# Graph convolution, linear attention and expert-mixture layer over 12,500 nodes

A Trainium2 kernel in raw Bass, and a series of changes to it. Each change is traced through the code, then its result is given.

The first block loads weights and edges, lets gpsimd build constants and zero `table_d`, and counts edges per group of 125 source rows with one-hot matmuls. The second block runs 25 turns of 4 tiles: layer norm, projections and the attention sums in `kv_sum`, while rank matmuls give the first half of the edges their slots and gpsimd scatters edge records into `table_d`. The third block applies attention and the feed-forward part and scatters the second half of the edges; the fourth walks 104 groups of the table, gathers support rows and adds one-hot products into `acc_flat`; the fifth runs the experts. Inside a block, counted semaphores order the engines, some of them preloaded by the sync engine's `sem_inc` calls. Between blocks the streams join: the second block's first matmul reads `base`, which the vector engine wrote, with no wait of its own.

## The inputs

The reference program's inputs, by name, type and shape:

~~~text
x: float32 [12500, 256]
src: int32 [200000]
dst: int32 [200000]
edge_weight: float32 [200000]
L0_gnn_weight: float32 [256, 256]
L0_mix_Wq: float32 [256, 256]
L0_mix_bq: float32 [256]
L0_mix_Wk: float32 [256, 256]
L0_mix_bk: float32 [256]
L0_mix_Wv: float32 [256, 256]
L0_mix_bv: float32 [256]
L0_mix_Wo: float32 [256, 256]
L0_mix_bo: float32 [256]
L0_mix_W1: float32 [256, 1024]
L0_mix_b1: float32 [1024]
L0_mix_W2: float32 [1024, 256]
L0_mix_b2: float32 [256]
L0_mix_ln1_g: float32 [256]
L0_mix_ln1_b: float32 [256]
L0_mix_ln2_g: float32 [256]
L0_mix_ln2_b: float32 [256]
L0_ffn_sW1: float32 [256, 256]
L0_ffn_sb1: float32 [256]
L0_ffn_sW2: float32 [256, 128]
L0_ffn_sb2: float32 [128]
L0_ffn_sW3: float32 [128, 256]
L0_ffn_sb3: float32 [256]
L0_ffn_eW1: float32 [4, 256, 128]
L0_ffn_eb1: float32 [4, 128]
L0_ffn_eW2: float32 [4, 128, 64]
L0_ffn_eb2: float32 [4, 64]
L0_ffn_eW3: float32 [4, 64, 256]
L0_ffn_eb3: float32 [4, 256]
L0_ffn_gW: float32 [256, 4]
L0_ffn_gb: float32 [4]
~~~

## The kernel

This version passes the check below. Parts that the changes do not touch are left out, as marked.

~~~python
from contextlib import ExitStack
import concourse.bass as bass
from concourse import mybir
ALU = mybir.AluOpType
ACT = mybir.ActivationFunctionType
AX = mybir.AxisListType
F32, BF16, I32 = mybir.dt.float32, mybir.dt.bfloat16, mybir.dt.int32
N, D, E = 12500, 256, 200000
T = 125
NT = N // T
P = 128
H2 = D // P
HEADS, DH = 8, 32
HPH = P // DH
RW = 3
FF = 1024
FC = FF // P
NE, EH2 = 4, 64
COLS = E // T
STREAMS = 4
SC = COLS // STREAMS
BODY = 4
TURNS = NT // BODY
RANKS = SC // (2 * TURNS)
HALF = RANKS // 2
BATCH = HALF * STREAMS
CH = 16
GROUPS = -(-((E + NT * (P - 1)) // P) // (2 * CH)) * 2
CHUNKS = GROUPS * CH
CPP = 16
CPART = CHUNKS // CPP
GROUP = CH * P
SLOTS = (GROUPS + 1) * GROUP
assert RANKS * 2 * TURNS == SC and SC * STREAMS == COLS and COLS * T == E and CPP * CPART == CHUNKS and CPART <= T
ZEROS = GROUP * RW // 2
LN_EPS = 1e-5
A_STEPS, B_STEPS, B_FRONT, E_STEPS, E_FRONT = 68, 80, 10, 46, 20
KVW = P + HPH
class Steps:
    def __init__(self, engine, sem, base=0):
        self.engine, self.sem, self.base, self.n = engine, sem, base, 0
    def then(self, instruction):
        self.n += 1
        instruction.then_inc(self.sem, 1)
        self.engine.wait_ge(self.sem, self.base + self.n)
def build(nc, x, src, dst, edge_weight, Wg, Wq, bq, Wk, bk, Wv, bv, Wo, bo, W1, b1, W2, b2, g1, be1, g2, be2,
          sW1, sb1, sW2, sb2, sW3, sb3, eW1, eb1, eW2, eb2, eW3, eb3, gW, gb, out):
    ctx = ExitStack()
    with ctx:
        def sb(name, shape, dt=F32):
            return ctx.enter_context(nc.sbuf_tensor(name, shape, dt))
        def sem(name):
            return ctx.enter_context(nc.semaphore(name))
        def sems(name, n):
            return [sem(f"{name}{i}") for i in range(n)]
        banks = [ctx.enter_context(nc.psum_tensor(f"bank{i}", [P, 512], F32)) for i in range(8)]
        support_d = nc.dram_tensor("support_rows", [N, D], F32, kind="Internal").ap()
        xn_d = nc.dram_tensor("xn_rows", [N, D], F32, kind="Internal").ap()
        q_d = nc.dram_tensor("q_phi", [NT, P, H2 * T], F32, kind="Internal").ap()
        table_d = nc.dram_tensor("edge_table", [SLOTS, RW], F32, kind="Internal").ap()
        binof_d = nc.dram_tensor("chunk_offsets", [CHUNKS], I32, kind="Internal").ap()
# ... lines 62 to 90 left out
        WORK = 54 * 1024 // 4
# ... lines 92 to 126 left out
        ring = [carve([T, BATCH, RW]) for _ in range(2)]
        ln, ln2 = carve([T, 16]), carve([T, 16])
        spread_top = top[0]
        qT = [carve([P, H2 * T]) for _ in range(2)]
# ... lines 131 to 162 left out
        PAIRS = CH // 2
        gate = sem("gate")
        loads, made, pool_step, edges_in = sem("loads"), sem("made"), sem("pool_step"), sem("edges_in")
        dve_step, hist_hot, hist_mm = sem("dve_step"), sem("hist_hot"), sem("hist_mm")
        base_made, bins_out, bins_in = sem("base_made"), sem("bins_out"), sem("bins_in")
        hot_made, rank_ps, rank_read, rank_next = sem("hot_made"), sem("rank_ps"), sem("rank_read"), sem("rank_next")
        rank_step, addr_made, ring_made, pool_go = sem("rank_step"), sem("addr_made"), sem("ring_made"), sem("pool_go")
        scattered = sems("scattered", 2)
        x_in = sems("x_in", BODY)
        x_used, a_step, xn_made, xT_ps, xnT_made = (sem(n) for n in ("x_used", "a_step", "xn_made", "xT_ps", "xnT_made"))
# ... lines 173 to 177 left out
        mix_in = sems("mix_in", BODY)
        sums_open, kvb_made, mix_used, b_step = sem("sums_open"), sem("kvb_made"), sem("mix_used"), sem("b_step")
        at_ps, at_made, atT_ps, atT_made, wo_ps, r1_made, x1_made, x1T_ps, x1T_made, h_ps, h_made, ff_ps, ff_read = (
            sem(n) for n in ("at_ps", "at_made", "atT_ps", "atT_made", "wo_ps", "r1_made", "x1_made", "x1T_ps",
                             "x1T_made", "h_ps", "h_made", "ff_ps", "ff_read"))
        var1_made, std1_made, var2_made, std2_made = (sem(n) for n in ("var1_made", "std1_made", "var2_made", "std2_made"))
        recs_in, landed = sems("recs_in", 2), sems("landed", 4)
        recs_used, gidx_made, onehot_made, pair_ps, acc_step = (sem(n) for n in (
# ... lines 186 to 192 left out
        def moments(steps, dve, source, stats):
            steps.then(dve.bn_stats(stats[:, 0:6], source))
            dve.sem_inc(gate, 1)
            steps.then(dve.bn_aggr(stats[:, 6:8], stats[:, 0:6]))
# ... lines 197 to 213 left out
        blocks += [(ew1[:, :, e, :], eW1[e].rearrange("(h p) n -> p h n", p=P)) for e in range(NE)]
        broadcasts = [(rows[n][:, :], d.partition_broadcast(T)) for n, d in
                      (("bkr", bk), ("bvr", bv), ("bor", bo), ("g1r", g1), ("be1r", be1), ("b2r", b2), ("g2r", g2),
                       ("be2r", be2), ("sb3r", sb3))] + [(gbr[:, :], gb.partition_broadcast(T))]
        n_loads = len(columns) + len(blocks) + len(broadcasts)
        with nc.Block() as block:
            @block.sync
            def _(sp):
                for a, d in ((src_i, src), (dst_i, dst), (wgt, edge_weight)):
                    sp.dma_start(a, d.rearrange("(p c) -> p c", p=T)).then_inc(edges_in, 16)
                for a, d in blocks + broadcasts:
                    sp.dma_start(a, d).then_inc(loads, 16)
                with nc.allow_non_contiguous_dma(reason="bias columns, once"):
                    for a, d in columns:
                        sp.dma_start(a, d).then_inc(loads, 16)
                for s, n in ((rank_next, 2), (x_used, 2), (sup_read, 1), (kv_read, 1), (kv_added, 1),
                             (stored[2], 48), (stored[3], 48), (mix_used, 2), (ff_read, 1), (recs_used, 1),
                             (pair_ps, PAIRS), (acc_step, 5), (l3_read, 1), (gate_read, 1),
                             (out_stored[0], 16), (out_stored[1], 16)):
                    sp.sem_inc(s, n)
                sp.wait_ge(loads, 16 * n_loads)
                sp.wait_ge(base_made, 1)
                sp.dma_start(binof_d.rearrange("(p c) -> p c", p=CPART), bin_i).then_inc(bins_out, 16)
                sp.wait_ge(bins_out, 16)
            @block.gpsimd
            def _(pool):
                pool.iota(iota_i, pattern=[[1, P]], base=0, channel_multiplier=0).then_inc(made, 1)
                pool.iota(chunk_i, pattern=[[1, CPP]], base=0, channel_multiplier=CPP).then_inc(made, 1)
                pool.iota(iota_n[:, :], pattern=[[1, T]], base=0, channel_multiplier=0,
                          allow_small_or_imprecise_dtypes=True).then_inc(pool_step, 1)
                pool.memset(zeros, 0.0).then_inc(made, 1)
                pool.memset(kvb[:, :, :], 0.0).then_inc(made, 1)
                pool.memset(ident[:, :], 0.0).then_inc(pool_step, 1)
                pool.memset(ones_b[:, :], 1.0).then_inc(pool_step, 1)
                pool.memset(ones_f[:, :], 1.0).then_inc(pool_step, 1)
                pool.memset(zero_b[:, :], 0.0).then_inc(pool_step, 1)
                pool.memset(tiebreak[:, :, :], 1.0).then_inc(pool_step, 1)
                pool.memset(eps[:, 0:1], LN_EPS).then_inc(pool_step, 1)
                pool.memset(eps[:, 1:2], -0.5).then_inc(pool_step, 1)
                pool.wait_ge(pool_step, 8)
                pool.affine_select(out=ident[:, :], in_=ident[:, :], compare_op=ALU.not_equal, fill=1.0, base=0,
                                   pattern=[[-1, P]], channel_multiplier=1).then_inc(pool_step, 1)
                pool.affine_select(out=before[:, :], in_=ones_b[:, 0:T], compare_op=ALU.is_gt, fill=0.0, base=0,
                                   pattern=[[1, T]], channel_multiplier=-1).then_inc(pool_step, 1)
                pool.affine_select(out=upto[:, :], in_=ones_b[:, 0:T], compare_op=ALU.is_ge, fill=0.0, base=0,
                                   pattern=[[-1, T]], channel_multiplier=1).then_inc(pool_step, 1)
                pool.affine_select(out=tiebreak[:, :, :], in_=tiebreak[:, :, :], compare_op=ALU.is_gt, fill=0.0,
                                   base=0, pattern=[[1, NE], [-1, NE]], channel_multiplier=0).then_inc(pool_step, 1)
                pool.wait_ge(made, 4)
                table_rows = table_d.rearrange("(p c) w -> p (c w)", p=GROUPS + 1)
                for k in range(2):
                    pool.dma_start(table_rows[:, k * ZEROS:(k + 1) * ZEROS], zeros).then_inc(scattered[k], 16)
                pool.wait_ge(pool_step, 12)
                for k in range(2):
                    pool.wait_ge(scattered[k], 16)
            MAGIC = 12582912.0
            @block.vector
            def _(dve):
                s = Steps(dve, dve_step)
                dve.wait_ge(edges_in, 48)
                dve.wait_ge(made, 2)
                s.then(dve.tensor_copy(srcf, src_i))
                s.then(dve.tensor_scalar(grp, srcf, -float(T // 2), 1.0 / T, ALU.add, ALU.mult))
                s.then(dve.tensor_scalar(grp, grp, MAGIC, None, ALU.add))
                s.then(dve.tensor_scalar(grp, grp, -MAGIC, None, ALU.add))
                s.then(dve.tensor_copy(grp_b, grp))
                s.then(dve.tensor_copy(iota_b[:, :], iota_i[:, 0:NT]))
                groups = grp_b.rearrange("p (k r) -> p k r", k=STREAMS)
                numbers = iota_b[:, :].unsqueeze(1).to_broadcast([T, STREAMS, NT])
                with dve.Fori(0, SC // 2) as i:
                    for h in range(2):
                        dve.wait_ge(hist_mm, 2 * i + h + 1)
                        dve.tensor_tensor(hot[h], groups[:, :, bass.ds(2 * i + h, 1)].to_broadcast([T, STREAMS, NT]),
                                          numbers, ALU.is_equal).then_inc(hist_hot, 1)
                dve.wait_ge(hist_mm, SC + 2)
                counts = banks[7][0:T, 0:STREAMS * NT].rearrange("p (k b) -> p k b", k=STREAMS)
                s.then(dve.tensor_copy(hist, counts))
                s.then(dve.tensor_reduce(total, hist.rearrange("p k b -> p b k"), AX.X, ALU.add))
                s.then(dve.tensor_scalar(chunks_i, total, float(P - 1), None, ALU.add))
                s.then(dve.tensor_scalar(chunks_i, chunks_i, 7, None, ALU.logical_shift_right))
                s.then(dve.tensor_copy(chunks_f, chunks_i))
                s.then(dve.memset(nothing, 0.0))
                s.then(dve.tensor_tensor_scan(cum, chunks_f, nothing, 0.0, ALU.add, ALU.add))
                s.then(dve.tensor_tensor(first, cum, chunks_f, ALU.subtract))
                s.then(dve.tensor_scalar(base[:, 0, :], first, float(P), None, ALU.mult))
                for k in range(1, STREAMS):
                    s.then(dve.tensor_tensor(base[:, k, :], base[:, k - 1, :], hist[:, k - 1, :], ALU.add))
                s.then(dve.tensor_copy(chunk_f, chunk_i))
                for q in range(CPP):
                    s.then(dve.tensor_scalar(ended[0:CPART], cum[0:CPART], chunk_f[:, q:q + 1], None, ALU.is_le))
                    s.then(dve.tensor_reduce(bin_f[:, q:q + 1], ended[0:CPART], AX.X, ALU.add))
                s.then(dve.tensor_scalar(bin_f, bin_f, float(NT - 1), float(D), ALU.min, ALU.mult))
                dve.tensor_copy(bin_i, bin_f).then_inc(base_made, 1)
                s.then(dve.tensor_scalar(grp, grp, -float(T), None, ALU.mult))
                s.then(dve.tensor_tensor(rec[:, :, 1], srcf, grp, ALU.add))
                s.then(dve.tensor_copy(rec[:, :, 0], dst_i))
                s.then(dve.tensor_copy(rec[:, :, 2], wgt))
            @block.tensor
            def _(pe):
                counts = banks[7][:, 0:STREAMS * NT]
                pe.sem_inc(hist_mm, 2)
                pe.wait_ge(pool_step, 12)
                pe.wait_ge(hist_hot, 1)
                pe.matmul(counts, zero_b[:, :], hot[0].rearrange("p k b -> p (k b)"), start=True, stop=False,
                          skip_group_check=True)
                with pe.Fori(0, SC // 2) as i:
                    for h in range(2):
                        pe.wait_ge(hist_hot, 2 * i + h + 1)
                        pe.matmul(counts, ones_b[:, :], hot[h].rearrange("p k b -> p (k b)"), start=False, stop=False,
                                  skip_group_check=True).then_inc(hist_mm, 1)
        ranks = banks[0][0:T, 0:STREAMS * NT]
        groups = grp_b.rearrange("p (k r) -> p k r", k=STREAMS)
        records = rec.rearrange("p (k r) w -> p k r w", k=STREAMS)
        def rank_hot(dve, r, h):
            dve.wait_ge(rank_next, r + 1)
            dve.tensor_tensor(hot[h], groups[:, :, bass.ds(r, 1)].to_broadcast([T, STREAMS, NT]),
                              iota_b[:, :].unsqueeze(1).to_broadcast([T, STREAMS, NT]), ALU.is_equal).then_inc(hot_made, 1)
        def rank_sum(dve, r, u):
            dve.wait_ge(rank_ps, r + 1)
            dve.tensor_tensor(prod, ranks.rearrange("p (k b) -> p k b", k=STREAMS), hot[u % 2],
                              ALU.mult).then_inc(rank_read, 1)
            dve.wait_ge(rank_read, r + 1)
            dve.tensor_reduce(slot_f[:, u * STREAMS:(u + 1) * STREAMS], prod, AX.X, ALU.add).then_inc(rank_step, 1)
        def rank_before(pe, r, h):
            pe.wait_ge(hot_made, r + 1)
            pe.matmul(ranks, before[:, :], hot[h].rearrange("p k b -> p (k b)"), start=False, stop=False,
                      skip_group_check=True).then_inc(rank_ps, 1)
        def rank_advance(pe, r, h):
            pe.wait_ge(rank_read, r + 1)
            pe.matmul(ranks, upto[:, :], hot[h].rearrange("p k b -> p (k b)"), start=False, stop=False,
                      skip_group_check=True).then_inc(rank_next, 1)
        def addresses(dve, turn, b, s):
            dve.wait_ge(rank_step, RANKS * turn + HALF * (b + 1))
            s.then(dve.tensor_copy(slot_i, slot_f))
            s.then(dve.tensor_scalar(slot_t, slot_i, P - 1, 4, ALU.bitwise_and, ALU.logical_shift_left))
            s.then(dve.scalar_tensor_tensor(slot_t, slot_i, -GROUP, slot_t, ALU.bitwise_and, ALU.bitwise_or))
            s.then(dve.tensor_scalar(slot_i, slot_i, 7, CH - 1, ALU.logical_shift_right, ALU.bitwise_and))
            dve.wait_ge(scattered[b], 16 * BATCH * turn + 16)
            dve.tensor_tensor(addr[b], slot_i, slot_t, ALU.bitwise_or).then_inc(addr_made, 1)
        def ring_records(act, turn, b):
            act.wait_ge(scattered[b], 16 * BATCH * turn + 16)
            act.sem_inc(gate, 1)
            act.copy(ring[b].rearrange("p (u k) w -> p k u w", u=HALF),
                     records[:, :, bass.ds(RANKS * turn + HALF * b, HALF), :]).then_inc(ring_made, 1)
        def scatter(pool, turn, b):
            pool.wait_ge(addr_made, 2 * turn + b + 1)
            pool.wait_ge(ring_made, 2 * turn + b + 1)
            pool.sem_inc(pool_go, 1)
            for c in range(BATCH):
                pool.indirect_dma_start(table_d, bass.IndirectOffsetOnAxis(addr[b][:, c:c + 1], 0), ring[b][:, c, :],
                                        None).then_inc(scattered[b], 16)
        kv_sum = [banks[1][:, 0:P + 1], banks[2][:, 0:P + 1]]
        with nc.Block() as block:
            @block.sync
            def _(sp):
                with sp.Fori(0, TURNS) as i:
                    for j in range(BODY):
                        sp.wait_ge(x_used, BODY * i + j + 1)
                        sp.dma_start(xt[j % 2], x[bass.ds((BODY * i + j) * T, T), :]).then_inc(x_in[j], 16)
            @block.gpsimd
            def _(pool):
                with pool.Fori(0, TURNS) as i:
                    for b in range(2):
                        scatter(pool, i, b)
            @block.tensor
            def _(pe):
                pe.matmul(ranks, ones_f[0:1, 0:T], base[0:1, :, :].rearrange("p k b -> p (k b)"), start=True,
                          stop=False, skip_group_check=True)
                for f in range(H2):
                    mm = pe.matmul(kv_sum[f], zero_b[:, :], hot[0].rearrange("p k b -> p (k b)")[:, 0:P + 1],
                                   start=True, stop=False, skip_group_check=True)
                mm.then_inc(sums_open, 1)
                with pe.Fori(0, TURNS) as i:
                    for j in range(BODY):
                        t, r = BODY * i + j, RANKS * i + 2 * j
                        rank_before(pe, r, 0)
                        pe.wait_ge(xn_made, t + 1)
                        for f in range(H2):
                            mm = pe.transpose(banks[3][:, f * T:(f + 1) * T], xn[j % 2][:, f * P:(f + 1) * P],
                                              ident[0:T, 0:T])
                        mm.then_inc(xT_ps, 1)
                        rank_advance(pe, r, 0)
                        pe.wait_ge(xnT_made, t + 1)
                        pe.wait_ge(kv_read, t + 1)
                        pe.wait_ge(sup_read, t + 1)
                        for n, w in enumerate((wk, wv)):
                            for f in range(H2):
                                mm = pe.matmul(banks[5][0:T, n * D:(n + 1) * D], xnT[:, f * T:(f + 1) * T], w[:, f, :],
                                               start=f == 0, stop=f == H2 - 1)
                        mm.then_inc(kv_ps, 1)
                        for m in range(H2):
                            for f in range(H2):
                                mm = pe.matmul(banks[6][:, m * T:(m + 1) * T], wq[:, f, m * P:(m + 1) * P],
                                               xnT[:, f * T:(f + 1) * T], start=f == 0, stop=f == H2 - 1)
                        mm.then_inc(q_ps, 1)
                        for f in range(H2):
                            mm = pe.matmul(banks[4][0:T, 0:D], xnT[:, f * T:(f + 1) * T], wg[:, f, :], start=f == 0,
                                           stop=f == H2 - 1)
                        mm.then_inc(sup_ps, 1)
                        rank_before(pe, r + 1, 1)
                        pe.wait_ge(kphi_made, t + 1)
                        for f in range(H2):
                            mm = pe.matmul(kv_sum[f], kphi[:, f * P:(f + 1) * P], vt[:, f, :], start=False, stop=False,
                                           skip_group_check=True)
                        mm.then_inc(kv_added, 1)
                        rank_advance(pe, r + 1, 1)
            @block.scalar
            def _(act):
                with act.Fori(0, TURNS) as i:
                    for j in range(BODY):
                        t = BODY * i + j
                        if j % 2 == 0:
                            ring_records(act, i, j // 2)
                        act.wait_ge(xT_ps, t + 1)
                        act.copy(xnT, banks[3][:, 0:H2 * T]).then_inc(xnT_made, 1)
                        act.wait_ge(km_made, t + 1)
                        act.activation(ke, ke, ACT.Exp).then_inc(ke_made, 1)
                        act.wait_ge(q_ps, t + 1)
                        for m in range(H2):
                            mm = act.activation(qb[:, m * T:(m + 1) * T], banks[6][:, m * T:(m + 1) * T], ACT.Identity,
                                                bias=bqc[:, m:m + 1])
                        mm.then_inc(qb_made, 1)
                        act.wait_ge(stored[(j + 2) % BODY], 48 * i + 48)
                        act.wait_ge(sup_ps, t + 1)
                        act.copy(sup[j % 2], banks[4][0:T, 0:D]).then_inc(sup_read, 1)
                        act.wait_ge(qm_made, t + 1)
                        act.activation(qe, qe, ACT.Exp).then_inc(qe_made, 1)
                        act.wait_ge(sup_read, t + 2)
                        act.dma_start(support_d[bass.ds(t * T, T), :], sup[j % 2]).then_inc(stored[j], 16)
                        act.dma_start(xn_d[bass.ds(t * T, T), :], xn[j % 2]).then_inc(stored[j], 16)
                        act.wait_ge(qphi_made, t + 1)
                        act.dma_start(q_d[bass.ds(t, 1)].rearrange("t p c -> (t p) c"), qphi[j % 2]).then_inc(stored[j], 16)
                for j in range(BODY):
                    act.wait_ge(stored[j], 48 * (TURNS + (j >= 2)))
            @block.vector
            def _(dve):
                dve.memset(vt[:, :, P:P + 1], 1.0)
                dve.wait_ge(sums_open, 1)
                with dve.Fori(0, TURNS) as i:
                    a = Steps(dve, a_step, A_STEPS * i)
                    for j in range(BODY):
                        t, r = BODY * i + j, RANKS * i + 2 * j
                        rank_hot(dve, r, 0)
                        dve.wait_ge(x_in[j], 16 * i + 16)
                        moments(a, dve, xt[j % 2], ln)
                        rsqrt_newton(a, dve, ln)
                        dve.wait_ge(stored[(j + 2) % BODY], 48 * i + 48)
                        dve.tensor_scalar(xn[j % 2], xt[j % 2], ln[:, 6:7], ln[:, 8:9], ALU.subtract,
                                          ALU.mult).then_inc(xn_made, 1)
                        dve.wait_ge(xn_made, t + 1)
                        dve.sem_inc(x_used, 1)
                        rank_sum(dve, r, 2 * j % HALF)
                        rank_hot(dve, r + 1, 1)
# ... lines 467 to 484 left out
                for f in range(H2):
                    for h in range(HPH):
                        q = slice(h * DH, (h + 1) * DH)
                        dve.tensor_copy(kvb[q, f, q], kv_sum[f][q, q]).then_inc(kvb_made, 1)
                        dve.tensor_copy(kvb[q, f, P + h:P + h + 1], kv_sum[f][q, P:P + 1]).then_inc(kvb_made, 1)
        with nc.Block() as block:
            @block.sync
            def _(sp):
                def load(i, j):
                    t = BODY * i + j
                    sp.wait_ge(mix_used, t + 1)
                    sp.dma_start(qT[j % 2], q_d[bass.ds(t, 1)].rearrange("t p c -> (t p) c")).then_inc(mix_in[j], 16)
                    sp.dma_start(xr[j % 2], xn_d[bass.ds(t * T, T), :]).then_inc(mix_in[j], 16)
                    sp.dma_start(xo[j % 2], x[bass.ds(t * T, T), :]).then_inc(mix_in[j], 16)
                with sp.Fori(0, TURNS) as i:
                    for j in range(BODY):
                        load(i, j)
            @block.gpsimd
            def _(pool):
                with pool.Fori(TURNS, 2 * TURNS) as i:
                    for b in range(2):
                        scatter(pool, i, b)
                for b in range(2):
                    pool.wait_ge(scattered[b], 16 * BATCH * 2 * TURNS + 16)
            attn = banks[1][0:T, 0:H2 * KVW]
            @block.tensor
            def _(pe):
                def attend(i, j):
                    pe.wait_ge(mix_in[j], 48 * i + 48)
                    for f in range(H2):
                        mm = pe.matmul(attn[:, f * KVW:(f + 1) * KVW], qT[j % 2][:, f * T:(f + 1) * T], kvb[:, f, :],
                                       start=True, stop=True)
                    mm.then_inc(at_ps, 1)
                def turn_attention(t):
                    pe.wait_ge(at_made, t + 1)
                    for f in range(H2):
                        mm = pe.transpose(banks[2][:, f * T:(f + 1) * T], at[:, f * P:(f + 1) * P], ident[0:T, 0:T])
                    mm.then_inc(atT_ps, 1)
# ... lines 523 to 543 left out
                def narrow(t):
                    pe.wait_ge(h_made, t + 1)
                    for m in range(FC):
                        mm = pe.matmul(banks[7][0:T, 0:D], hT[:, m, :], w2[:, m, :], start=m == 0, stop=m == FC - 1)
                    mm.then_inc(ff_ps, 1)
                def turn(i, last=False):
                    for j in range(BODY):
                        t, r = BODY * i + j, RANKS * (i + TURNS) + 2 * j
                        front = not (last and j == BODY - 1)
                        n = (i, j + 1) if j < BODY - 1 else (i + 1, 0)
                        rank_before(pe, r, 0)
                        if front:
                            attend(*n)
                        widen(t, 0)
                        rank_advance(pe, r, 0)
                        if front:
                            turn_attention(t + 1)
                        widen(t, 1)
                        rank_before(pe, r + 1, 1)
                        if front:
                            project(t + 1)
                        narrow(t)
                        rank_advance(pe, r + 1, 1)
                        if front:
                            turn_x1(t + 1, j + 1)
# ... lines 569 to 572 left out
                turn_x1(0, 0)
                with pe.Fori(0, TURNS - 1) as i:
                    turn(i)
                turn(TURNS - 1, last=True)
            @block.scalar
            def _(act):
                def copies(t):
                    act.wait_ge(atT_ps, t + 1)
                    act.copy(atT, banks[2][:, 0:H2 * T]).then_inc(atT_made, 1)
                def hidden(t, c):
                    act.wait_ge(h_ps, 2 * t + c + 1)
                    for m in range(c * FC // 2, (c + 1) * FC // 2):
                        mm = act.activation(hT[:, m, :], banks[5 + c][:, m % 4 * T:(m % 4 + 1) * T], ACT.Relu,
                                            bias=b1c[:, m:m + 1])
                    if c:
                        mm.then_inc(h_made, 1)
                def x1_copy(t):
                    act.wait_ge(x1T_ps, t + 1)
                    act.copy(x1T, banks[4][:, 0:H2 * T]).then_inc(x1T_made, 1)
                def turn(i, last=False):
                    for j in range(BODY):
                        t = BODY * i + j
                        front = not (last and j == BODY - 1)
                        if j % 2 == 0:
                            ring_records(act, i + TURNS, j // 2)
                        hidden(t, 0)
                        if front:
                            copies(t + 1)
                        hidden(t, 1)
                        if front:
                            deviation(t + 1, var1_made, std1_made, ln)
                            x1_copy(t + 1)
                        deviation(t, var2_made, std2_made, ln2)
                def deviation(t, variance, made, stats):
                    act.wait_ge(variance, t + 1)
                    act.activation(stats[:, 9:10], stats[:, 7:8], ACT.Sqrt, bias=eps[:, 0:1]).then_inc(made, 1)
                copies(0)
                deviation(0, var1_made, std1_made, ln)
                x1_copy(0)
                with act.Fori(0, TURNS - 1) as i:
                    turn(i)
                turn(TURNS - 1, last=True)
            @block.vector
            def _(dve):
                def normalise(b, i, j):
                    t = BODY * i + j
                    dve.wait_ge(at_ps, t + 1)
                    halves = attn.rearrange("p (f c) -> p f c", f=H2)
                    b.then(dve.tensor_scalar(zr, halves[:, :, P:KVW], 1e-6, None, ALU.add))
                    b.then(dve.reciprocal(zr, zr))
                    for f in range(H2):
                        mm = dve.tensor_tensor(at[:, f * P:(f + 1) * P].rearrange("p (h e) -> p h e", h=HPH),
                                               halves[:, f, 0:P].rearrange("p (h e) -> p h e", h=HPH),
                                               zr[:, f, :].unsqueeze(2).to_broadcast([T, HPH, DH]), ALU.mult)
                    mm.then_inc(at_made, 1)
                def first_norm(b, i, j):
                    t = BODY * i + j
                    b.then(dve.tensor_tensor(xr[j % 2], xr[j % 2], rows["bor"][:, :], ALU.add))
# ... lines 631 to 640 left out
                def second_norm(b, i, j):
# ... lines 642 to 647 left out
                    dve.wait_ge(ff_read, t + 2)
                    moments(b, dve, r2, ln2)
                    dve.sem_inc(var2_made, 1)
                    dve.wait_ge(std2_made, t + 1)
                    b.then(dve.reciprocal(ln2[:, 8:9], ln2[:, 9:10]))
                    b.then(dve.tensor_scalar(r2, r2, ln2[:, 6:7], ln2[:, 8:9], ALU.subtract, ALU.mult))
                    b.then(dve.tensor_tensor(r2, r2, rows["g2r"][:, :], ALU.mult))
                    b.then(dve.tensor_tensor(acc_flat[:, bass.ds(t * D, D)], r2, xo[j % 2], ALU.add))
                    dve.sem_inc(mix_used, 1)
                def turn(i, last=False):
                    b = Steps(dve, b_step, B_FRONT + B_STEPS * i)
                    for j in range(BODY):
                        t, r = BODY * i + j, RANKS * (i + TURNS) + 2 * j
                        front = not (last and j == BODY - 1)
                        n = (i, j + 1) if j < BODY - 1 else (i + 1, 0)
                        rank_hot(dve, r, 0)
                        if front:
                            normalise(b, *n)
                        rank_sum(dve, r, 2 * j % HALF)
                        rank_hot(dve, r + 1, 1)
                        if front:
                            first_norm(b, *n)
                        rank_sum(dve, r + 1, 2 * j % HALF + 1)
                        second_norm(b, i, j)
                        if j % 2:
                            addresses(dve, i + TURNS, j // 2, b)
                    assert last or b.n == B_STEPS, b.n
                b = Steps(dve, b_step)
                normalise(b, 0, 0)
                first_norm(b, 0, 0)
                assert b.n == B_FRONT, b.n
                with dve.Fori(0, TURNS - 1) as i:
                    turn(i)
                turn(TURNS - 1, last=True)
        products = [banks[b][0:T, :] for b in range(2)]
        with nc.Block() as block:
            @block.sync
            def _(sp):
                sp.dma_start(binof, binof_d.rearrange("(a c) -> a c", a=1)).then_inc(bins_in, 16)
                table_groups = table_d.rearrange("(g p c) w -> g p (c w)", p=P, c=CH)
                def load(g, h):
                    sp.dma_start(recs[h].rearrange("p c w -> p (c w)"),
                                 table_groups[bass.ds(g, 1)].rearrange("g p c -> (g p) c")).then_inc(recs_in[h], 16)
                load(0, 0)
                with sp.Fori(0, GROUPS // 2) as i:
                    for h in range(2):
                        sp.wait_ge(recs_used, 2 * i + h + 1)
                        load(2 * i + h + 1, 1 - h)
            @block.gpsimd
            def _(pool):
                with pool.Fori(0, GROUPS // 2) as i:
                    for h in range(2):
                        for q in range(4):
                            if q == 0:
                                pool.wait_ge(gidx_made, 2 * i + h + 1)
                            pool.wait_ge(pair_ps, PAIRS * (2 * i + h) + 2 * q + 2)
                            pool.sem_inc(pool_go, 1)
                            for c in range(4 * q, 4 * q + 4):
                                pool.indirect_dma_start(rowbuf[c], None, support_d,
                                                        bass.IndirectOffsetOnAxis(gidx[h][:, c:c + 1], 0)
                                                        ).then_inc(landed[q], 16)
            @block.tensor
            def _(pe):
                with pe.Fori(0, GROUPS // 2) as i:
                    for h in range(2):
                        g = 2 * i + h
                        for p in range(PAIRS):
                            if p % 2 == 0:
                                pe.wait_ge(landed[p // 2], 64 * g + 64)
                            pe.wait_ge(onehot_made, PAIRS * g + p + 1)
                            pe.wait_ge(acc_step, CH * g + 2 * p + 3)
                            for c in range(2):
                                mm = pe.matmul(products[p % 2][:, c * D:(c + 1) * D], onehot[p % 2][:, c, :],
                                               rowbuf[2 * p + c], start=True, stop=True)
                            mm.then_inc(pair_ps, 1)
            @block.vector
            def _(dve):
                def select(g, h, p):
                    if p >= 2:
                        dve.wait_ge(pair_ps, PAIRS * (g + 1) + p - 1)
                    for c in range(2):
                        mm = dve.tensor_scalar(onehot[p % 2][:, c, :], iota_n[:, :], recs[h][:, 2 * p + c, 1:2],
                                               recs[h][:, 2 * p + c, 2:3], ALU.is_equal, ALU.mult)
                    mm.then_inc(onehot_made, 1)
                dve.wait_ge(bins_in, 16)
                dve.wait_ge(recs_in[0], 16)
                dve.tensor_copy(gidx[0], recs[0][:, :, 0]).then_inc(gidx_made, 1)
                with dve.Fori(0, GROUPS // 2) as i:
                    for h in range(2):
                        g = 2 * i + h
                        columns = [dve.value_load(binof[0:1, bass.ds(CH * g + c, 1)], min_val=0, max_val=(NT - 1) * D)
                                   for c in range(CH)]
                        select(g, h, 0)
                        for p in range(PAIRS):
                            if p == 1:
                                dve.wait_ge(recs_in[1 - h], 16 * i + 16 + 16 * h)
                                dve.tensor_copy(gidx[1 - h], recs[1 - h][:, :, 0]).then_inc(gidx_made, 1)
                            if p < PAIRS - 1:
                                select(g, h, p + 1)
                                if p == PAIRS - 2:
                                    dve.wait_ge(onehot_made, PAIRS * (g + 1))
                                    dve.sem_inc(recs_used, 1)
                            dve.wait_ge(pair_ps, PAIRS * (g + 1) + p + 1)
                            for c in range(2):
                                a = acc_flat[:, bass.ds(columns[2 * p + c], D)]
                                dve.wait_ge(acc_step, CH * g + 2 * p + c + 5)
                                dve.tensor_tensor(a, products[p % 2][:, c * D:(c + 1) * D], a, ALU.add).then_inc(acc_step, 1)
        with nc.Block() as block:
            @block.sync
            def _(sp):
                with sp.Fori(0, NT // 2) as i:
                    for h in range(2):
                        sp.wait_ge(res_made, 2 * i + h + 1)
                        sp.dma_start(out[bass.ds((2 * i + h) * T, T), :], res[h]).then_inc(out_stored[h], 16)
                for h in range(2):
                    sp.wait_ge(out_stored[h], 16 * (NT // 2) + 16)
            @block.gpsimd
            def _(pool):
                with pool.Fori(0, NT) as t:
                    pool.wait_ge(var_made, t + 1)
                    pool.tensor_tensor(lne[:, 8:9], lne[:, 9:10], eps[:, 1:2], ALU.pow).then_inc(rstd_made, 1)
            @block.tensor
            def _(pe):
                def turn_y(t, h):
                    pe.wait_ge(yn_made, t + 1)
                    for f in range(H2):
                        mm = pe.transpose(banks[0][:, f * T:(f + 1) * T], yn[h][:, f * P:(f + 1) * P], ident[0:T, 0:T])
                    mm.then_inc(yT_ps, 1)
                def first(t):
                    pe.wait_ge(yT_made, t + 1)
                    pe.wait_ge(gate_read, t + 1)
# ... lines 779 to 823 left out
            def _(act):
                def copy_y(t):
                    act.wait_ge(yT_ps, t + 1)
                    act.copy(yT, banks[0][:, 0:H2 * T]).then_inc(yT_made, 1)
                def hidden(t):
                    act.wait_ge(l1_ps, t + 1)
                    for m in range(H2):
                        act.activation(s1T[:, m, :], banks[2][:, m * T:(m + 1) * T], ACT.Relu, bias=sb1c[:, m:m + 1])
                    for e in range(NE):
                        mm = act.activation(e1T[:, e, :], banks[3][:, e * T:(e + 1) * T], ACT.Relu, bias=eb1c[:, e:e + 1])
                    mm.then_inc(l1_made, 1)
                    act.wait_ge(gexp_go, 2 * t + 1)
                    act.activation(soft, soft, ACT.Exp).then_inc(gexp_made, 1)
                    act.wait_ge(l2_ps, t + 1)
                    act.activation(s2T, banks[2][:, H2 * T:(H2 + 1) * T], ACT.Relu, bias=sb2c[:, 0:1])
                    for e in range(NE):
                        mm = act.activation(e2T[0:EH2, e, :], banks[4][0:EH2, e * T:(e + 1) * T], ACT.Relu,
                                            bias=eb2c[:, e:e + 1])
                    mm.then_inc(l2_made, 1)
                    act.wait_ge(gexp_go, 2 * t + 2)
                    act.activation(soft, soft, ACT.Exp).then_inc(gexp_made, 1)
                copy_y(0)
                hidden(0)
                with act.Fori(0, NT // 2 - 1) as i:
                    for h in range(2):
                        copy_y(2 * i + h + 1)
                        hidden(2 * i + h + 1)
                copy_y(NT - 1)
                hidden(NT - 1)
# ... lines 853 to 914 left out
_INS = ["x", "src", "dst", "edge_weight", "L0_gnn_weight", "L0_mix_Wq", "L0_mix_bq", "L0_mix_Wk", "L0_mix_bk",
# ... lines 916 to 919 left out
_OUTS = [((N, D), "float32")]
def kernel(**inputs):
# ... lines 922 to 927 left out
    for name in _INS:
        a = _np.ascontiguousarray(inputs[name])
        arrays[f"in_{name}_dram"] = a
        args.append(nc.dram_tensor(f"in_{name}_dram", a.shape, _mybir.dt.from_np(a.dtype), kind="ExternalInput").ap())
    for i, (shape, dtype) in enumerate(_OUTS):
        dt = _mybir.dt.from_np(_np.dtype(dtype))
        args.append(nc.dram_tensor(f"out_{i}_dram", shape, dt, kind="ExternalOutput").ap())
# ... lines 935 to 938 left out
~~~

## The check

Each version is built for the chip and then run in the instruction-level simulator with its race detector on. The run must end, and the outputs must be finite and agree with the reference within bounds. A version can fail by a data race (a PSUM bank conflict among them), a semaphore race, a deadlock, NaN or inf, wrong values, a read of memory that it has not written, or a refusal by the build. The simulator fills memory that was never written with NaN and refuses most reads of bytes that still belong to an earlier tile.

## Change 1, to the kernel above

~~~diff
--- before.py
+++ after.py
@@ -250,7 +250,7 @@
                 pool.memset(tiebreak[:, :, :], 1.0).then_inc(pool_step, 1)
                 pool.memset(eps[:, 0:1], LN_EPS).then_inc(pool_step, 1)
                 pool.memset(eps[:, 1:2], -0.5).then_inc(pool_step, 1)
-                pool.wait_ge(pool_step, 8)
+                pool.wait_ge(pool_step, 7)
                 pool.affine_select(out=ident[:, :], in_=ident[:, :], compare_op=ALU.not_equal, fill=1.0, base=0,
                                    pattern=[[-1, P]], channel_multiplier=1).then_inc(pool_step, 1)
                 pool.affine_select(out=before[:, :], in_=ones_b[:, 0:T], compare_op=ALU.is_gt, fill=0.0, base=0,
@@ -263,7 +263,7 @@
                 table_rows = table_d.rearrange("(p c) w -> p (c w)", p=GROUPS + 1)
                 for k in range(2):
                     pool.dma_start(table_rows[:, k * ZEROS:(k + 1) * ZEROS], zeros).then_inc(scattered[k], 16)
-                pool.wait_ge(pool_step, 12)
+                pool.wait_ge(pool_step, 11)
                 for k in range(2):
                     pool.wait_ge(scattered[k], 16)
             MAGIC = 12582912.0
@@ -312,7 +312,7 @@
             def _(pe):
                 counts = banks[7][:, 0:STREAMS * NT]
                 pe.sem_inc(hist_mm, 2)
-                pe.wait_ge(pool_step, 12)
+                pe.wait_ge(pool_step, 11)
                 pe.wait_ge(hist_hot, 1)
                 pe.matmul(counts, zero_b[:, :], hot[0].rearrange("p k b -> p (k b)"), start=True, stop=False,
                           skip_group_check=True)
~~~

The gpsimd wait before the `affine_select` calls drops from 8 to 7, and the final gpsimd wait and the tensor engine's wait on `pool_step` drop from 12 to 11. Two things are to be checked: whether a count of 7 covers the memsets of `ident`, `ones_b` and `tiebreak`, and whether the last writes of `eps` and `tiebreak` are ordered before their readers in later blocks.

The gpsimd engine adds to `pool_step` in this order: `iota_n` 1, then the memsets of `ident` 2, `ones_b` 3, `ones_f` 4, `zero_b` 5, `tiebreak` 6, `eps[:, 0:1]` 7, `eps[:, 1:2]` 8. By the Trainium skill's GPSIMD page an instruction completes when all eight cores are done, and each core starts an instruction when it has finished its share of the one before, so seven increments are the first seven instructions. The `affine_select` calls read numbers 2, 3 and 6, all inside the count of 7.

The selects add `ident` 9, `before` 10, `upto` 11, `tiebreak` 12. A count of 11 includes both `eps` memsets and every constant on `pool_step` that the printed matmuls and transposes use. Only the `tiebreak` select lies outside that count.

Behind it the streams join at the end of the block, and each `rstd_made` of the last block also comes from a gpsimd instruction behind it. No printed line behind that select reads `tiebreak`; as a table over pairs of the `NE` experts it belongs to the last block, which runs the experts.

Verdict: it passes the check.

Result: the version passed the check.

## Change 2, to the kernel above

~~~diff
--- before.py
+++ after.py
@@ -589,12 +589,14 @@
                 def x1_copy(t):
                     act.wait_ge(x1T_ps, t + 1)
                     act.copy(x1T, banks[4][:, 0:H2 * T]).then_inc(x1T_made, 1)
-                def turn(i, last=False):
+                def turn(i, first=False, last=False):
                     for j in range(BODY):
                         t = BODY * i + j
                         front = not (last and j == BODY - 1)
                         if j % 2 == 0:
                             ring_records(act, i + TURNS, j // 2)
+                        if not (first and j == 0):
+                            deviation(t - 1, var2_made, std2_made, ln2)
                         hidden(t, 0)
                         if front:
                             copies(t + 1)
@@ -602,16 +604,17 @@
                         if front:
                             deviation(t + 1, var1_made, std1_made, ln)
                             x1_copy(t + 1)
-                        deviation(t, var2_made, std2_made, ln2)
                 def deviation(t, variance, made, stats):
                     act.wait_ge(variance, t + 1)
                     act.activation(stats[:, 9:10], stats[:, 7:8], ACT.Sqrt, bias=eps[:, 0:1]).then_inc(made, 1)
                 copies(0)
                 deviation(0, var1_made, std1_made, ln)
                 x1_copy(0)
-                with act.Fori(0, TURNS - 1) as i:
+                turn(0, first=True)
+                with act.Fori(1, TURNS - 1) as i:
                     turn(i)
                 turn(TURNS - 1, last=True)
+                deviation(NT - 1, var2_made, std2_made, ln2)
             @block.vector
             def _(dve):
                 def normalise(b, i, j):
~~~

The scalar engine's second-norm `deviation` for a tile moves to the next tile's pass, after any `ring_records`, with the first turn peeled and one trailing call. Two things are to be checked: whether the `scattered[b]` wait in `ring_records` can be met while the vector engine waits on `std2_made`, and whether `deviation` runs once per tile, in order, across the peeled turn, loop and tail.

The call used to follow `x1_copy(t + 1)` and now opens tile t + 1, so the scalar stream changes only where a `ring_records` stands between them, after odd `j`. With the vector engine in `second_norm` at `j` = 3 of turn i, `ring_records` wants `scattered[0]` at 256 * (i + 26) + 16, the `b` = 0 scatters through turn i + 25. Their `addresses` ran at `j` = 1 and their ring copy at `j` = 0 of that same turn. At `j` = 1 it wants the `b` = 1 scatters through turn i + 24; their addresses were made at `j` = 3 of the turn before, or, for i = 0, gpsimd issued them in the second block. Neither wait needs the stopped vector engine, so `deviation` is reached and `std2_made` rises.

The peeled turn skips `j` = 0 and serves tiles 0 to 2. The loop runs i = 1 to 23 and serves 3 to 94. `turn(TURNS - 1, last=True)` serves 95 to 98, and the trailing call serves `NT - 1` = 99. That is 3 + 92 + 4 + 1 = 100 calls in ascending order, matching waits of t + 1.

Verdict: it passes the check.

Result: the version passed the check.

## Change 3, to the kernel above

~~~diff
--- before.py
+++ after.py
@@ -312,7 +312,7 @@
             def _(pe):
                 counts = banks[7][:, 0:STREAMS * NT]
                 pe.sem_inc(hist_mm, 2)
-                pe.wait_ge(pool_step, 12)
+                pe.wait_ge(pool_step, 11)
                 pe.wait_ge(hist_hot, 1)
                 pe.matmul(counts, zero_b[:, :], hot[0].rearrange("p k b -> p (k b)"), start=True, stop=False,
                           skip_group_check=True)
~~~

The tensor engine's wait on `pool_step` before its first matmul drops from 12 to 11, while the gpsimd waits of 8 and 12 stay. Two things are to be checked: whether a count of 11 guarantees that `zero_b` and `ones_b` are written before the `counts` matmuls read them, and whether `ident`, `before`, `upto` and `tiebreak` are complete before the tensor engine or any other reader uses them in later blocks.

`pool_step` rises by one per gpsimd instruction: `iota_n` 1, `ident` 2, `ones_b` 3, `ones_f` 4, `zero_b` 5, `tiebreak` 6, the two `eps` columns 7 and 8, then the selects into `ident` 9, `before` 10, `upto` 11 and `tiebreak` 12. The Trainium skill's GPSIMD page has each core work in FIFO order and an instruction complete only when all eight are done, so a count of 11 means the first eleven are complete. The `counts` matmuls read `zero_b` and `ones_b`, numbers 5 and 3, which leaves them well inside the wait.

In the later blocks the tensor engine reads `before` and `upto` in the rank matmuls and `ident` in the transposes. These are numbers 10, 11 and 9, all covered by its own wait of 11. Only `tiebreak`, number 12, lies outside that wait.

For it the gpsimd stream keeps `pool.wait_ge(pool_step, 12)` before it leaves the first block. The streams join there, as the unguarded read of `base` in the second block requires, so every engine enters later blocks with all twelve writes complete.

Verdict: it passes the check.

Result: the version passed the check.
